# A change to a kernel

A Trainium2 kernel in raw Bass. Each change is traced through the code before it is run; then its result is given, and at the end why.

## The inputs

From the reference program:

~~~python
kernel_name = 'mk_decoder_postln_d1_seqx_r8_3322b9'
~~~

The reference program's inputs, by name, type and shape:

~~~text
x: float32 [8, 256, 128]
ctx_1024: float32 [8, 256, 128]
L0_attn_Wq: float32 [128, 128]
L0_attn_bq: float32 [128]
L0_attn_Wk: float32 [128, 128]
L0_attn_bk: float32 [128]
L0_attn_Wv: float32 [128, 128]
L0_attn_bv: float32 [128]
L0_attn_Wo: float32 [128, 128]
L0_attn_bo: float32 [128]
L0_xattn_Wq: float32 [128, 8]
L0_xattn_bq: float32 [8]
L0_xattn_Wout: float32 [128, 128]
L0_xattn_bout: float32 [128]
L0_ffn_Wg: float32 [8, 128]
L0_ffn_W1: float32 [8, 128, 512]
L0_ffn_W2: float32 [8, 256, 128]
~~~

## The kernel

This version passes the check below. Parts that the changes do not touch are left out, as marked.

~~~python
from contextlib import ExitStack
import concourse.bass as bass
from concourse import mybir
F32 = mybir.dt.float32
F32R = mybir.dt.float32r
F16 = mybir.dt.float16
I32 = mybir.dt.int32
U32 = mybir.dt.uint32
ALU = mybir.AluOpType
ACT = mybir.ActivationFunctionType
AX = mybir.AxisListType
P = 128
B, S, D = 8, 256, 128
N = B * S
NT = N // P
# ... lines 16 to 18 left out
E, K2 = 8, 2
FF = 256
CAP = N * K2 * 5 // 4 // E
NBLK = CAP // P
DENSE = 2
SPARSE = E - DENSE
LN_EPS = 1e-5
ATT_EPS = 1e-6
ROW = D + E + 2
FAR = 8192
LOW = -3.0e38
STRIDE = 2048
AWAY = SPARSE * STRIDE
ROUND128 = float(3 << 29)
# ... lines 33 to 36 left out
T_ID, T_HEAD, T_SCALE, T_DESC, T_TOK, T_COL, T_BASE, T_TRI, T_NEG, T_END = (
    0, 128, 272, 280, 288, 304, 334, 342, 470, 598)
S_ANY, S_MASK, S_END = 0, 128, 136
RSQRT_SEED = float(0x5F1FFFF9)
RSQRT_A, RSQRT_B = 0.703952253, 0.703952253 * 2.38924456
RSQRT_OPS = 8
# ... lines 43 to 47 left out
class Order:
    def __init__(self, eng, sem):
        self.eng, self.sem, self.n = eng, sem, 0
    def mark(self, ins):
        self.n += 1
        ins.then_inc(self.sem, 1)
        return self.n
    def wait(self, n):
        self.eng.wait_ge(self.sem, n)
    def done(self, ins):
        self.n += 1
        ins.then_inc(self.sem, 1)
        self.eng.wait_ge(self.sem, self.n)
def units():
    dense = [(e, 4 * g, 4) for g in range(NT // 4) for e in range(DENSE)]
    sparse = [(e, b0, n) for e in range(DENSE, E) for b0, n in ((0, 3), (3, 2))]
    return dense, sparse
def decoder_layer(nc, xt, xr, ctxt, weights, vectors, tables, sel, tok, dft, idft, w1, w2, out):
    ctx = ExitStack()
    with ctx:
        def sb(name, shape, dt=F32):
            return ctx.enter_context(nc.sbuf_tensor(name, shape, dt))
        def sem(name):
            return ctx.enter_context(nc.semaphore(name))
# ... lines 72 to 78 left out
        tab = sb("tab", [P, T_END])
# ... lines 80 to 85 left out
        ident = tab[:, T_ID:T_ID + P]
# ... lines 87 to 97 left out
        negmean = sb("negmean", [P, 1])
# ... lines 99 to 110 left out
        mv = sb("mv", [P, NT, 2])
        var = sb("var", [P, NT])
        rs = sb("rs", [P, NT])
        ra = sb("ra", [P, NT])
        nmr = sb("nmr", [P, NT])
        x1 = sb("x1", [P, NT, D])
# ... lines 117 to 141 left out
        ssq = sb("ssq", [P, NT])
        H = NT // 2
        x2g = sb("x2g", [P, NT, ROW])
        x2Th = sb("x2Th", [P, 2, 4 * P], F32R)
        x2Tl = sb("x2Tl", [P, 2, 4 * P], F32R)
        lg = sb("lg", [P, NT, E])
        eq = sb("eq", [P, NT, E])
        wt = sb("wt", [P, NT, E])
        best = sb("best", [P, 2, NT])
        code = sb("code", [P, 2, NT])
        oh = sb("oh", [P, NT, 2, E])
# ... lines 153 to 159 stand in the diff
        ohs = sb("ohs", [P, NT, 2, E])
        slot = sb("slot", [P, NT, 2])
        near = sb("near", [P, NT, 2])
        nrow = sb("nrow", [P, NT, 2])
        col = sb("col", [P, NT, 2])
        hot_row = ctxT[:, :].bitcast(F16).rearrange("p (t k s) -> p t k s", k=2, s=P)
        hot_col = sb("hot_col", [P, NT, 2, NCOL], F16)
        gidx = sb("gidx", [P, NCOL], U32)
        xe = sb("xe", [P, SPARSE, NBLK, ROW])
        upper = sb("upper", [P, SPARSE, NBLK])
        idx = sb("idx", [P, SPARSE, NBLK], U32)
# ... lines 171 to 173 left out
        ye = [y[:, :, :].rearrange("p t d -> p (t d)")[:, 0:SPARSE // 2 * NBLK * D].rearrange(
            "p (s b d) -> p s b d", s=SPARSE // 2, b=NBLK) for y in (x, x1)]
        dacc = r
        lower = ctxT[:, :].rearrange("p (t d) -> p t d", d=D)
        higher = x2g[:, :, 0:D]
        res = xT[:, :].rearrange("p (t d) -> p t d", d=D)
        bank = [ctx.enter_context(nc.psum_tensor(f"bank{i}", [P, 512], F32)) for i in range(8)]
        pqk = [bank[i][:, :].rearrange("p (a n) -> p a n", a=2) for i in (0, 7)]
        pv = bank[1][:, 0:2 * VX].rearrange("p (t n) -> p t n", t=2)
        pkT = bank[2][:, 0:S].rearrange("p (t n) -> p t n", t=2)
        pnum = bank[3][:, :].rearrange("p (t n) -> p t n", t=2)
        poT = bank[4][:, 0:S]
        py = bank[5][:, 0:2 * VX].rearrange("p (t n) -> p t n", t=2)
        pkk = bank[6][:, 0:D + HEADS]
        pkc = bank[7][:, 0:P].rearrange("p (b t c) -> p t b c", t=2, b=B)
        pqb, pcen, pwox = (bank[4][:, S + FC * i:S + FC * (i + 1)] for i in range(3))
        pxo, pbx = bank[4][:, 304:304 + E + D], bank[4][:, 0:E + D]
        pkf = bank[0][:, P:2 * P].rearrange("p (a n) -> p a n", a=2)
        pqf = bank[1][:, 0:P].rearrange("p (a n) -> p a n", a=2)
        pcorr = bank[3][:, 0:S]
        prT = bank[4][:, 0:P].rearrange("p (n h) -> p n h", h=2)
        pod = bank[0][:, 0:D]
        psd = bank[3][:, S:S + E]
        pr2 = [bank[i][:, :].rearrange("p (t d) -> p t d", d=D) for i in (5, 6, 7, 2)]
        pog = bank[1][:, P:P + NT * E].rearrange("p (t e) -> p t e", e=E)
        ppos = bank[3][:, 0:NT * E].rearrange("p (t e) -> p t e", e=E)
        pidx = bank[2][:, 0:NCOL]
        pT = bank[5]
        pT2 = [bank[4], bank[5], bank[5], bank[5]]
        pH = [bank[0], bank[1], bank[3], bank[4]]
        pY = [bank[6][:, :].rearrange("p (t n) -> p t n", n=D), bank[7][:, :].rearrange("p (t n) -> p t n", n=D)]
        ld_w = sem("ld_w")
# ... lines 206 to 211 stand in the diff
        ld_dft = sem("ld_dft")
        ld_w1 = sem("ld_w1")
        ld_moe = sem("ld_moe")
        W1_high = sem("W1_high")
        W1_split = sem("W1_split")
        x2T_high = sem("x2T_high")
        x2T_split = sem("x2T_split")
        xeT_split = sem("xeT_split")
        sums_begun = sem("sums_begun")
        consts_set = sem("consts_set")
        xe_set = sem("xe_set")
# ... lines 223 to 236 left out
        num_raw = sem("num_raw")
        o_ready = sem("o_ready")
        oT_raw = sem("oT_raw")
        oT_copied = sem("oT_copied")
        y_raw = sem("y_raw")
        y_summed = sem("y_summed")
        one_set = sem("one_set")
        fold_raw = sem("fold_raw")
        fold_copied = sem("fold_copied")
        cen_raw = sem("cen_raw")
        cen_ready = sem("cen_ready")
# ... lines 248 to 254 stand in the diff
        kf_scaled = sem("kf_scaled")
        qc_ready = sem("qc_ready")
        qf_raw = sem("qf_raw")
        spec_ready = sem("spec_ready")
        corr_raw = sem("corr_raw")
        top_ready = sem("top_ready")
        c_exp = sem("c_exp")
        xf_ready = sem("xf_ready")
        rT_raw = sem("rT_raw")
        x2T_raw = sem("x2T_raw")
        pair_ready = sem("pair_ready")
# ... lines 266 to 270 left out
        mean_set = sem("mean_set")
        rT_ready = sem("rT_ready")
        sd_raw = sem("sd_raw")
        od_raw = sem("od_raw")
        od_copied = sem("od_copied")
        spread_ready = sem("spread_ready")
        og_raw = sem("og_raw")
        O_raw = [sem(f"O_raw{g}") for g in range(4)]
        squared = sem("squared")
        x2_scale = sem("x2_scale")
        x2_set = [sem(f"x2_set{g}") for g in range(4)]
        diff_ready = sem("diff_ready")
# ... lines 283 to 288 stand in the diff
        cols_ready = sem("cols_ready")
        inverse_raw = sem("inverse_raw")
        gidx_ready = sem("gidx_ready")
        x2_stored = sem("x2_stored")
        upper_ready = sem("upper_ready")
        placed_lower = sem("placed_lower")
        placed_upper = sem("placed_upper")
        xeT_raw = sem("xeT_raw")
        xeT_high = sem("xeT_high")
        h_raw = sem("h_raw")
        h_gelu = sem("h_gelu")
# ... lines 300 to 307 left out
        norm3_ready = sem("norm3_ready")
        out_dve = sem("out_dve")
        out_act = sem("out_act")
        out_stored = sem("out_stored")
        dense, sparse = units()
        every = dense + sparse
        DLAG = 2
        def sparse_unit(u):
            return u - len(dense)
        block = ctx.enter_context(nc.Block())
        @block.sync
# ... lines 319 to 331 stand in the diff
            sp.dma_start(tok16[:, :, :], tok.rearrange("p (t c) -> p t c", c=NCOL)).then_inc(ld_tok, 16)
            sp.dma_start(selb, sel[:, S_END:].rearrange("p (b s) -> p b s", b=B)).then_inc(ld_sel, 16)
            sp.dma_start(W1[:, :, :], w1.rearrange("e d f -> d e f")).then_inc(ld_w1, 16)
            sp.dma_start(W2[:, :, :, :], w2.rearrange("e (c f) d -> f e c d", f=P)).then_inc(ld_moe, 16)
            sp.wait_ge(xe_set, 1)
            sp.dma_start(sum_d.rearrange("(p n) d -> p (n d)", p=P),
# ... lines 338 to 343 stand in the diff
                             x2g[:, 4 * g:4 * g + 4, :]).then_inc(x2_stored, 16)
            sp.wait_ge(placed_lower, 16 * NBLK * (SPARSE - 1))
            for h in range(2):
                sp.dma_start(lower[:, H * h:H * (h + 1), :],
                             sum_d[0:N, :].rearrange("(p t) d -> p t d", p=P)[:, H * h:H * (h + 1), :]
                             ).then_inc(ld_lower[h], 16)
            sp.wait_ge(placed_upper, 16 * NBLK)
            for g in range(4):
                sp.dma_start(higher[:, 4 * g:4 * g + 4, :],
                             sum_d[N:2 * N, :].rearrange("(p t) d -> p t d", p=P)[:, 4 * g:4 * g + 4, :]
                             ).then_inc(ld_upper[g], 16)
            for g in range(4):
                sp.wait_ge(out_dve, g + 1)
                sp.wait_ge(out_act, g + 1)
                sp.dma_start(out[512 * g:512 * (g + 1), :].rearrange("(t p) d -> p t d", p=P),
                             res[:, 4 * g:4 * g + 4, :]).then_inc(out_stored, 16)
            sp.wait_ge(out_stored, 64)
        @block.tensor
        def _(pe):
            def keep_warm(n, into=bank[6]):
                for _ in range(n):
                    nc.tensor.matmul(into[:, :].rearrange("p (a n) -> p a n", a=4), ones16[:, :], ones16[:, :].unsqueeze(1).broadcast_to([P, 4, P]),
                                     start=True, stop=True)
# ... lines 367 to 381 left out
            def turn_k(b):
                pe.wait_ge(qk_phi, b + 1)
                if b == 0:
                    pe.wait_ge(ld_tab, 16)
# ... lines 386 to 426 left out
            def project_ctx(b):
# ... lines 428 to 430 left out
                for t in range(2):
                    j = 2 * b + t
                    last = nc.tensor.matmul(bank[7][:, XC * j:XC * j + NCTX], ctxT[:, P * j:P * (j + 1)],
# ... lines 434 to 441 left out
            def centre():
                pe.wait_ge(one_set, 1)
                nc.tensor.matmul(pcen, negmean[:, 0:1].broadcast_to([P, P]), W[:, W_XQ:W_XQ + FC], start=True, stop=True
                                 ).then_inc(cen_raw, 1)
            def fold():
                pe.wait_ge(cen_ready, 1)
                nc.tensor.matmul(pqb, W[:, W_BO:W_BO + 1].broadcast_to([P, P]), W[:, W_C:W_C + FC], start=True, stop=True
                                 ).then_inc(fold_raw, 1)
            def fold_o():
                pe.wait_ge(ld_w2, 16)
                pe.wait_ge(fold_copied, 1)
                pe.wait_ge(mean_set, 1)
                nc.tensor.matmul(pwox, W[:, W_OR:W_OR + D], W[:, W_C:W_C + FC], start=True, stop=True)
                nc.tensor.matmul(pxo, W[:, W_XT:W_XT + D], W[:, W_C + XC:W_C + FC + D], start=True, stop=True)
# ... lines 456 to 462 stand in the diff
                t = 2 * (b % 2)
                last = nc.tensor.matmul(pr2[b // 2][:, t:t + 2, :], selb[:, b, :], od[:, :].unsqueeze(1).broadcast_to([P, 2, D]),
                                        start=False, stop=True, skip_group_check=True)
                if b % 2:
                    last.then_inc(O_raw[b // 2], 1)
            pe.wait_ge(consts_set, 1)
            keep_warm(8)
            pe.wait_ge(ld_w, 16)
            centre()
            for i in range(ROUNDS):
# ... lines 473 to 502 left out
            keep_warm(2)
# ... lines 504 to 507 left out
            keep_warm(5, bank[2])
            pe.wait_ge(qc_ready, 1)
            spectrum(pqf, qc).then_inc(qf_raw, 1)
            keep_warm(1, bank[2])
            pe.wait_ge(spec_ready, 1)
            nc.tensor.matmul(pcorr, s1[:, 0:1].broadcast_to([P, P]), inv[:, 0, :], start=True, stop=False)
            pe.wait_ge(spec_ready, 2)
            nc.tensor.matmul(pcorr, s2[:, 0:1].broadcast_to([P, P]), inv[:, 1, :], start=False, stop=True).then_inc(corr_raw, 1)
            nc.tensor.matmul(pog.rearrange("p t e -> p (t e)"), ident, lg[:, :, :].rearrange("p t e -> p (t e)"), start=True, stop=False,
                             skip_group_check=True)
            pe.wait_ge(y_summed, B)
# ... lines 519 to 525 stand in the diff
            for h in range(2):
                for a in range(2):
                    last = nc.tensor.matmul(prT[:, :, h], inv[:, a, P * h:P * (h + 1)], xf[:, a, :],
# ... lines 529 to 551 stand in the diff
                nc.tensor.matmul(ppos, ones16[:, :], base16[:, :].unsqueeze(1).broadcast_to([P, NT, E]), start=True, stop=False,
                                 skip_group_check=True)
                nc.tensor.matmul(ppos, tri16[:, :], m16[:, :, :], start=False, stop=False, skip_group_check=True)
                for i in range(NT - 1):
                    last = nc.tensor.matmul(ppos[:, i + 1:NT, :], ones16[:, :], m16[:, i:i + 1, :].broadcast_to([P, NT - 1 - i, E]),
                                            start=False, stop=(i == NT - 2), skip_group_check=True)
                last.then_inc(pos_raw, 1)
            def inverse(tiles, n):
                if tiles[0] == 0:
                    pe.wait_ge(x2_set[3], 1)
                    pe.wait_ge(cols_ready, 1)
# ... lines 563 to 569 left out
            def turn_x2(i):
# ... lines 571 to 575 left out
                for t in range(4):
                    last = nc.tensor.transpose(pT2[i][:, P * t:P * (t + 1)], x2g[:, 4 * i + t, 0:D], ident)
                last.then_inc(x2T_raw, 1)
            def up(u):
# ... lines 580 to 587 left out
                for f, h in enumerate((0, 2, 1, 3)):
                    if u == 0 and h == 2:
                        pe.wait_ge(keep_ready, 1)
# ... lines 591 to 610 left out
            def turn_xe(u):
# ... lines 612 to 616 left out
                for t in range(n):
                    last = nc.tensor.transpose(pT[:, P * t:P * (t + 1)], xe[:, e - DENSE, b0 + t, 0:D], ident)
                last.then_inc(xeT_raw, 1)
            ranks()
            keep_warm(14, bank[0])
            turn_x2(0)
            keep_warm(4, bank[0])
# ... lines 624 to 650 left out
        def _(act):
# ... lines 652 to 674 left out
            act.wait_ge(one_set, 1)
# ... lines 676 to 679 left out
                    qk_part(i, 0)
                if 3 <= i <= B + 2:
                    copy_oT(i - 3)
                if 1 <= i <= B:
                    copy_kT(i - 1)
                if i < B:
                    qk_part(i, 1)
                if B <= i <= B + 1:
                    high_w1(i - B)
            def norm1(g):
                act.wait_ge(norm1_ready, 1)
# ... lines 691 to 701 stand in the diff
                scaled(one[:, 0, :], 0, c)
# ... lines 703 to 717 stand in the diff
                act.wait_ge(O_raw[g], 1)
                for t in range(4):
                    last = nc.scalar.activation(x2g[:, 4 * g + t, 0:D], pr2[g][:, t, :], ACT.Square, accum_out=ssq[:, 4 * g + t:4 * g + t + 1])
                last.then_inc(squared, 1)
            def norm2(g):
                act.wait_ge(x2_scale, 1)
                for t in range(4):
                    last = nc.scalar.activation(x2g[:, 4 * g + t, 0:D], pr2[g][:, t, :], ACT.Copy, scale=rs[:, 4 * g + t:4 * g + t + 1])
                last.then_inc(x2_set[g], 1)
            def norm(to, tiles, count, n, done):
                act.wait_ge(count, n)
                for t in tiles:
                    last = nc.scalar.activation(to(t), r[:, t, :], ACT.Identity, scale=rs[:, t:t + 1], bias=nmr[:, t:t + 1])
                last.then_inc(done, 1)
            def high_x2T(i):
                act.wait_ge(x2T_raw, i + 1)
                if i >= 2:
                    act.wait_ge(h_raw, 4 * DENSE * (i - 1))
                nc.scalar.activation(x2Th[:, i % 2, :], pT2[i][:, :], ACT.Copy).then_inc(x2T_high, 1)
            def gates():
                act.wait_ge(diff_ready, 1)
                nc.scalar.activation(th[:, :], gd[:, :], ACT.Tanh, scale=0.5).then_inc(gate_tanh, 1)
# ... lines 740 to 755 left out
            gates()
# ... lines 757 to 777 left out
                if u + 1 < len(every):
                    copy_xe(u + 1)
                gelu(u)
            for g in range(4):
                norm(lambda t: res[:, t, :], range(4 * g + NORM3_DVE[g], 4 * g + 4), norm3_ready, g // 2 + 1, out_act)
        @block.gpsimd
        def _(pool):
            order = Order(pool, pool_o)
            nc.gpsimd.memset(ones16[:, :], 1.0).then_inc(consts_set, 1)
            nc.gpsimd.memset(negmean[:, :], -1.0 / D)
            nc.gpsimd.memset(one[:, :], 1.0).then_inc(one_set, 1)
# ... lines 789 to 795 stand in the diff
                                        vec[:, V_O:V_O + D].unsqueeze(1).broadcast_to([P, 2, D]), ALU.add).then_inc(xbias, 1)
            nc.gpsimd.tensor_tensor(W[:, W_CC:W_CC + D], ident, negmean[:, 0:1].broadcast_to([P, D]), ALU.add).then_inc(mean_set, 1)
            pool.wait_ge(ld_x, 16)
# ... lines 799 to 814 stand in the diff
                for b in range(b0, b0 + n):
                    nc.gpsimd.indirect_dma_start(
                        xe[:, s, b, :], None, x2_d[:, :],
                        bass.IndirectOffsetOnAxis(ap=gidx[:, NBLK * s + b:NBLK * s + b + 1], axis=0),
                        bounds_check=N - 1, oob_is_err=False).then_inc(gathered[sparse_unit(u)], 16)
            def add_rows(u):
                e, b0, n = every[u]
                s = e - DENSE
                pool.wait_ge(idx_ready, s + 1)
                pool.wait_ge(ye_taken, u + 1)
                for b in range(b0, b0 + n):
                    nc.gpsimd.indirect_dma_start(
# ... lines 827 to 833 stand in the diff
            for u in range(len(dense), len(every)):
                gather(u)
            for u in range(len(dense), len(every)):
                add_rows(u)
            for g in (2, 3):
                pool.wait_ge(lower_summed, g + 1)
                pool.wait_ge(ld_upper[g], 16)
                nc.gpsimd.tensor_tensor(r[:, 4 * g:4 * g + 4, :], r[:, 4 * g:4 * g + 4, :],
                                        higher[:, 4 * g:4 * g + 4, :], ALU.add).then_inc(summed_pool, 1)
        @block.vector
        def _(dve):
            order = Order(dve, dve_o)
            tt, ts, stt = nc.vector.tensor_tensor, nc.vector.tensor_scalar, nc.vector.scalar_tensor_tensor
            def bias_v(b):
# ... lines 848 to 852 left out
                tt(v[:, b % 4, :, HEADS:], pv, vec[:, V_V:V_V + VX].unsqueeze(1).broadcast_to([P, 2, VX]),
                   ALU.add).then_inc(v_biased, 1)
            def phi_qk(b):
# ... lines 856 to 859 left out
                stt(phi[:, b % 2, :, :], qke[:, b % 2, :, :], 1.0, qkr[:, b % 2, :, :], ALU.min, ALU.add).then_inc(qk_phi, 1)
            def mask_kk(b):
                dve.wait_ge(kk_raw, b + 1)
                if b == 0:
                    dve.wait_ge(ld_tab, 16)
                if b >= 2:
                    dve.wait_ge(num_raw, b - 1)
                tt(kvm[:, b % 2, HEADS:], pkk[:, HEADS:], tab[:, T_HEAD + HEADS:T_HEAD + HEADS + D], ALU.mult)
                stt(kvm[:, b % 2, 0:HEADS], pkk[:, 0:HEADS], ATT_EPS, tab[:, T_HEAD:T_HEAD + HEADS],
                    ALU.add, ALU.mult).then_inc(kk_masked, 1)
            def normaliser(b):
                dve.wait_ge(num_raw, b + 1)
                return order.mark(ts(z0[:, :, :], pnum[:, :, 0:HEADS], ATT_EPS, None, ALU.add))
            def normaliser_inverse(after):
                order.wait(after)
                return order.mark(nc.vector.reciprocal(z1[:, :, :], z0[:, :, :]))
            def normalise(b, after):
                if b >= 2:
                    dve.wait_ge(oT_raw, b - 1)
                order.wait(after)
                tt(o[:, b % 2, :, :].rearrange("p t (h c) -> p t h c", c=DK),
                   pnum[:, :, HEADS:HEADS + D].rearrange("p t (h c) -> p t h c", c=DK),
                   z1[:, :, :].unsqueeze(3).broadcast_to([P, 2, HEADS, DK]), ALU.mult).then_inc(o_ready, 1)
            def residual1(b):
# ... lines 884 to 886 left out
                tt(r[:, j:j + 2, :], py[:, :, 0:D], x[:, j:j + 2, :], ALU.add)
                dve.wait_ge(v_biased, b + 1)
                tt(qr[:, j:j + 2, :], py[:, :, D:], v[:, b % 4, :, HEADS + D:], ALU.add).then_inc(y_summed, 1)
            def statistics(t0, t1, count, n):
                dve.wait_ge(count, n)
                for t in range(t0, t1):
                    last = nc.vector.bn_stats(stats[:, t, :], r[:, t, :])
                return order.mark(last)
            def moments(t0, t1, after):
                order.wait(after)
                for t in range(t0, t1):
                    last = nc.vector.bn_aggr(mv[:, t, :], stats[:, t, :])
                return order.mark(last)
            def rsqrt_step(k, t0, t1, after, done=None, of_sums=False):
                v, y, a = var[:, t0:t1], rs[:, t0:t1], ra[:, t0:t1]
                order.wait(after)
                if k == 0 and of_sums:
                    ins = ts(v, ssq[:, t0:t1], 1.0 / D, LN_EPS, ALU.mult, ALU.add)
                elif k == 0:
                    ins = ts(v, mv[:, t0:t1, 1:2].rearrange("p t o -> p (t o)"), LN_EPS, None, ALU.add)
                elif k == 1:
                    ins = ts(y.bitcast(I32), v.bitcast(I32), -0.5, RSQRT_SEED, ALU.mult, ALU.add)
                elif k == 2:
                    ins = stt(a, y, -RSQRT_A, y, ALU.mult, ALU.mult)
                elif k == 4:
                    ins = stt(y, a, RSQRT_B, y, ALU.add, ALU.mult)
                elif k == 5:
                    ins = stt(a, y, -0.5, y, ALU.mult, ALU.mult)
                elif k == 7:
                    ins = stt(y, a, 1.5000003, y, ALU.add, ALU.mult)
                else:
                    ins = tt(a, a, v, ALU.mult)
                if done:
                    ins.then_inc(done, 1)
                    return None
                return order.mark(ins)
            def shift(t0, t1, after):
                order.wait(after)
                return stt(nmr[:, t0:t1], mv[:, t0:t1, 0:1].rearrange("p t o -> p (t o)"), -1.0, rs[:, t0:t1],
                           ALU.mult, ALU.mult)
            def apply_norm(to, t):
                return ts(to(t), r[:, t, :], mv[:, t, 0:1], rs[:, t:t + 1], ALU.subtract, ALU.mult)
            def centre():
                dve.wait_ge(cen_raw, 1)
                tt(W[:, W_C:W_C + FC], W[:, W_XQ:W_XQ + FC], pcen, ALU.add).then_inc(cen_ready, 1)
# ... lines 932 to 934 left out
            def split_w1(e):
                dve.wait_ge(W1_high, e + 1)
                tt(W1l[:, e, :], W1[:, e, :], W1h[:, e, :].bitcast(F32), ALU.subtract).then_inc(W1_split, 1)
# ... lines 938 to 945 left out
            order.done(nc.vector.memset(top2[:, :], LOW))
            stats_n, moments_n = 0, 0
            for i in range(ROUNDS):
# ... lines 949 to 958 left out
                    bias_v(i)
                if 1 <= i <= B:
                    mask_kk(i - 1)
                if i == B - 1:
                    phi_qk(i)
                if 3 <= i <= B + 2:
                    residual1(i - 3)
                if i < B - 1:
                    phi_qk(i)
                if 3 <= i <= B + 2:
# ... lines 969 to 975 stand in the diff
            rs_n = moments_n
            for k in range(RSQRT_OPS):
                rs_n = rsqrt_step(k, 0, NT, rs_n)
                if k == 0:
                    dve.wait_ge(kc_raw, B)
                    tt(kc[:, :, :].rearrange("p t (b c) -> p t b c", c=XC), pkc,
                       vec[:, V_XQ:V_XQ + XC].unsqueeze(1).unsqueeze(1).broadcast_to([P, 2, B, XC]), ALU.add).then_inc(kc_ready, 1)
            shift(0, NT, rs_n).then_inc(norm1_ready, 1)
            order.done(tt(qm[:, :, 0:XC], qr[:, :, 0:XC], rs[:, :].unsqueeze(2).broadcast_to([P, NT, XC]), ALU.mult))
            tt(lg[:, :, :], qr[:, :, XC:], rs[:, :].unsqueeze(2).broadcast_to([P, NT, E]), ALU.mult)
            tt(qc[:, :, :].rearrange("p t (b c) -> p b t c", c=XC), qm[:, :, 0:XC].rearrange("p (b t) c -> p b t c", t=2),
               vec[:, V_XQ:V_XQ + XC].unsqueeze(1).unsqueeze(1).broadcast_to([P, B, 2, XC]), ALU.add).then_inc(qc_ready, 1)
# ... lines 988 to 991 left out
            nc.vector.tensor_tensor_reduce(
                out=junk[:, 0:P], in0=qf, in1=k1[:, :, :].rearrange("p a n -> p (a n)"), scale=1.0, scalar=0.0,
                op0=ALU.mult, op1=ALU.add, accum_out=s1[:, :]).then_inc(spec_ready, 1)
            nc.vector.tensor_tensor_reduce(
                out=junk2[:, 0:P], in0=qf, in1=k2[:, :, :].rearrange("p a n -> p (a n)"), scale=1.0, scalar=0.0,
                op0=ALU.mult, op1=ALU.add, accum_out=s2[:, :]).then_inc(spec_ready, 1)
            dve.wait_ge(corr_raw, 1)
            order.done(nc.vector.max(top1[:, :], pcorr))
            order.done(nc.vector.match_replace(corr1[:, :], top1[:, :], pcorr, LOW))
            ts(ntop[:, :], top1[:, 0:1], -1.0, None, ALU.mult).then_inc(top_ready, 1)
            order.done(nc.vector.max(top2[:, 16 - TOPK:24 - TOPK], corr1[:, :]))
            order.done(nc.vector.match_replace(corr2[:, :], top2[:, 0:8], corr1[:, :], LOW))
            dve.wait_ge(c_exp, 1)
            order.done(stt(cw[:, :], corr2[:, :], LOW, cexp[:, :], ALU.is_equal, ALU.mult, accum_out=csum[:, :]))
            nc.vector.tensor_tensor_reduce(out=junk[:, :], in0=cw[:, :], in1=inv[:, 0, :], scale=1.0, scalar=0.0,
                                           op0=ALU.mult, op1=ALU.add, accum_out=wa[:, :])
            order.done(nc.vector.tensor_tensor_reduce(out=junk2[:, :], in0=cw[:, :], in1=inv[:, 1, :], scale=1.0, scalar=0.0,
                                                      op0=ALU.mult, op1=ALU.add, accum_out=wb[:, :]))
            dve.wait_ge(kf_scaled, 2)
            order.done(ts(xf[:, :, :], va[:, :, :], wa[:, 0:1], None, ALU.mult))
            stt(xf[:, :, :], vb[:, :, :], wb[:, 0:1], xf[:, :, :], ALU.mult, ALU.add).then_inc(xf_ready, 1)
            crec_n = order.mark(nc.vector.reciprocal(crec[:, :], csum[:, :]))
            split_w1(1)
            dve.wait_ge(rT_raw, 1)
            order.wait(crec_n)
            ts(rT[:, :, :].rearrange("p b (c h) -> p (b c) h", h=2), prT, crec[:, 0:1], None, ALU.mult).then_inc(rT_ready, 1)
            def gating(u):
                e, t0, n = every[u]
                for c in range(2):
# ... lines 1021 to 1024 left out
                    tt(hT[:, u % NH, c, 0:P * n], pH[2 + c][:, 0:P * n], gel[:, c, 0:P * n], ALU.mult).then_inc(h_ready, 1)
            def spread_scores():
                dve.wait_ge(ld_sel, 32)
                dve.wait_ge(sd_raw, 1)
                tt(spread[:, :, :], psd.unsqueeze(1).broadcast_to([P, B, E]),
                   pick_t[:, S_MASK:S_MASK + B].unsqueeze(2).broadcast_to([P, B, E]), ALU.mult).then_inc(spread_ready, 1)
            def pick(k, of):
                order.done(nc.vector.tensor_reduce(best[:, k, :], of, AX.X, ALU.max))
                order.done(tt(eq[:, :, :], of, best[:, k, :].unsqueeze(2).broadcast_to([P, NT, E]), ALU.is_equal))
                order.done(tt(wt[:, :, :], eq[:, :, :], desc, ALU.mult))
                order.done(nc.vector.tensor_reduce(code[:, k, :], wt[:, :, :], AX.X, ALU.max))
                return tt(oh[:, :, k, :], desc, code[:, k, :].unsqueeze(2).broadcast_to([P, NT, E]), ALU.is_equal)
            def slots_and_scale():
# ... lines 1038 to 1067 stand in the diff
                   col[:, :, :].rearrange("p t k -> p (t k)").unsqueeze(2).broadcast_to([P, 2 * NT, NCOL]),
                   ALU.is_equal).then_inc(cols_set, 1)
            def weigh_cols():
                dve.wait_ge(cols_set, 1)
                dve.wait_ge(ld_tok, 16)
                hot = hot_col[:, :, :, :].rearrange("p t k c -> p (t k) c")
                tt(hot, hot, tok16[:, :, :], ALU.mult).then_inc(cols_ready, 1)
            def rows(t0):
                tt(hot_row[:, t0:t0 + 4, :, :].rearrange("p t k s -> p (t k) s"),
                   neg16[:, :].unsqueeze(1).broadcast_to([P, 8, P]),
                   nrow[:, t0:t0 + 4, :].rearrange("p t k -> p (t k)").unsqueeze(2).broadcast_to([P, 8, P]),
                   ALU.is_equal).then_inc(rows_ready, 1)
            def split_x2T(i):
                dve.wait_ge(x2T_high, i + 1)
                if i >= 2:
                    dve.wait_ge(h_raw, 4 * DENSE * (i - 1))
                tt(x2Tl[:, i % 2, :], pT2[i][:, :], x2Th[:, i % 2, :].bitcast(F32), ALU.subtract
                   ).then_inc(x2T_split, 1)
            def split_xeT(u):
# ... lines 1087 to 1091 left out
                tt(xeTl[:, u % 2, 0:P * n], pT[:, 0:P * n], xeTh[:, u % 2, 0:P * n].bitcast(F32), ALU.subtract
                   ).then_inc(xeT_split, 1)
            def take_dense(u):
                e, t0, n = every[u]
                dve.wait_ge(ye_raw, u + 1)
                dve.wait_ge(gates_ready, 1)
# ... lines 1098 to 1100 left out
                for t in range(n):
                    j = t0 + t
                    base = x2g[:, j, 0:D] if e == 0 else dacc[:, j, :]
                    last = stt(dacc[:, j, :], pY[u % 2][:, t, :], x2g[:, j, D + e:D + e + 1], base, ALU.mult, ALU.add)
                last.then_inc(ye_taken, 1)
            def take_sparse(u):
                e, b0, n = every[u]
                s = e - DENSE
                if b0 == 0:
                    for k in range(2):
                        dve.wait_ge(gathered[sparse_unit(u) + k], 16 * every[u + k][2])
                    ts(upper[:, s, :], xe[:, s, :, D + E + 1], float(E - e), float(N), ALU.is_equal, ALU.mult
                       ).then_inc(upper_ready, 1)
                    dve.wait_ge(upper_ready, s + 1)
                    stt(idx[:, s, :], xe[:, s, :, D + E], float(FAR), upper[:, s, :], ALU.add, ALU.add
                        ).then_inc(idx_ready, 1)
                dve.wait_ge(ye_raw, u + 1)
                tt(ye[s // 3][:, s % 3, b0:b0 + n, :], pY[u % 2][:, 0:n, :],
                   xe[:, s, b0:b0 + n, D + e:D + e + 1].broadcast_to([P, n, D]), ALU.mult).then_inc(ye_taken, 1)
            desc = tab[:, T_DESC:T_DESC + E].unsqueeze(1).broadcast_to([P, NT, E])
            spread_scores()
            dve.wait_ge(og_raw, 1)
            order.done(pick(0, pog))
            order.done(stt(lg[:, :, :], oh[:, :, 0, :], LOW, pog, ALU.mult, ALU.add))
            order.done(pick(1, lg[:, :, :]))
# ... lines 1126 to 1133 stand in the diff
            for t in range(4, NT, 4):
                rows(t)
            dve.wait_ge(inverse_raw, 1)
            ts(gidx[:, :], pidx, float(N), None, ALU.add).then_inc(gidx_ready, 1)
            gating(0)
            split_x2T(1)
            gating(1)
            gating(2)
            take_dense(0)
            gating(3)
            split_x2T(2)
# ... lines 1145 to 1167 left out
            def norm3(g):
                for t in range(4 * g, 4 * g + NORM3_DVE[g]):
                    ins = apply_norm(lambda t: res[:, t, :], t)
                ins.then_inc(out_dve, 1)
            def bn3(t):
                dve.wait_ge(summed_dve if t < H else summed_pool, t % H // 4 + 1)
                return order.mark(nc.vector.bn_stats(stats[:, t, :], r[:, t, :]))
            dve.wait_ge(ye_taken, len(every))
            for g in range(4):
                if g % 2 == 0:
                    dve.wait_ge(ld_lower[g // 2], 16)
                tt(r[:, 4 * g:4 * g + 4, :], dacc[:, 4 * g:4 * g + 4, :], lower[:, 4 * g:4 * g + 4, :], ALU.add
                   ).then_inc(lower_summed, 1)
            for g in range(2):
                dve.wait_ge(lower_summed, g + 1)
                dve.wait_ge(ld_upper[g], 16)
                tt(r[:, 4 * g:4 * g + 4, :], r[:, 4 * g:4 * g + 4, :], higher[:, 4 * g:4 * g + 4, :], ALU.add
# ... lines 1185 to 1188 left out
            for k in range(RSQRT_OPS):
# ... lines 1190 to 1194 left out
            for k in range(RSQRT_OPS):
# ... lines 1196 to 1201 left out
def kernel(x, ctx_1024, L0_attn_Wq, L0_attn_bq, L0_attn_Wk, L0_attn_bk, L0_attn_Wv, L0_attn_bv, L0_attn_Wo,
# ... lines 1203 to 1215 left out
    tab = np.zeros((P, T_END), np.float32)
    tab[:, T_ID:T_ID + P] = np.eye(P)
    tab[:, T_HEAD:T_HEAD + HEADS] = p // DK == np.arange(HEADS)[None]
    tab[:, T_HEAD + HEADS:T_HEAD + HEADS + D] = p // DK == np.arange(D)[None] // DK
# ... lines 1220 to 1222 left out
    for i, c in enumerate([scale * mean, scale * rest * mean, -scale * rest * mean, scale * (1 - rest) * mean,
                           scale, scale * rest, -scale * rest, scale * (1 - rest)]):
        tab[:, T_SCALE + i] = c
    tab[:, T_DESC:T_DESC + E] = E - np.arange(E)
    tab[:, T_TOK:T_TOK + NT] = NT * p + np.arange(NT)[None] - FAR
    tab[:, T_COL:T_COL + NCOL] = STRIDE * (np.arange(NCOL) // NBLK) + P * (np.arange(NCOL) % NBLK)
    tab[:, T_BASE:T_BASE + E] = np.where(np.arange(E) < DENSE, AWAY, STRIDE * (np.arange(E) - DENSE)) / P
    tab[:, T_TRI:T_TRI + P] = p < np.arange(P)[None]
    tab[:, T_NEG:T_NEG + P] = -np.arange(P)
# ... lines 1232 to 1243 left out
    arrays = {
        "xt": np.ascontiguousarray(xr.T), "xr": xr, "ctxt": np.ascontiguousarray(a(ctx_1024).reshape(N, D).T),
        "weights": np.ascontiguousarray(weights), "vectors": vectors, "tables": tab, "sel": sel, "tok": tok16,
# ... lines 1247 to 1256 left out
~~~

## The check

Each version is built for the chip and then run in the instruction-level simulator with its race detector on. The run must end, and the outputs must be finite and agree with the reference within bounds. A version can fail by a data race, a semaphore race, a deadlock, NaN or inf, wrong values, a read of memory that it has not written, or a refusal by the build. The simulator fills memory that was never written with NaN and refuses most reads of bytes that still belong to an earlier tile.

## Change 1, to the kernel above

~~~diff
--- before.py
+++ after.py
@@ -153,7 +153,7 @@
         m16 = sb("m16", [P, NT, E], F16)
         gd = sb("gd", [P, NT])
         th = sb("th", [P, NT])
-        part = sb("part", [P, NT])
+        half = sb("half", [P, NT, E])
         side = sb("side", [P, NT, E])
         gate = sb("gate", [P, NT, E])
         keep = sb("keep", [P, NT, DENSE])
@@ -206,6 +206,7 @@
         ld_w2 = sem("ld_w2")
         ld_vec = sem("ld_vec")
         ld_tab = sem("ld_tab")
+        ld_tab2 = sem("ld_tab2")
         ld_xT = [sem(f"ld_xT{i}") for i in range(4)]
         ld_x = sem("ld_x")
         ld_ctx = sem("ld_ctx")
@@ -248,7 +249,7 @@
         wox_raw = sem("wox_raw")
         wox_copied = sem("wox_copied")
         norm1_ready = sem("norm1_ready")
-        x1_act = sem("x1_act")
+        x1_set = [sem(f"x1_set{g}") for g in range(4)]
         kc_raw = sem("kc_raw")
         kc_ready = sem("kc_ready")
         kf_raw = sem("kf_raw")
@@ -283,6 +284,7 @@
         gate_tanh = sem("gate_tanh")
         keep_ready = sem("keep_ready")
         code_set = sem("code_set")
+        tok_set = sem("tok_set")
         gates_ready = sem("gates_ready")
         rows_ready = sem("rows_ready")
         cols_set = sem("cols_set")
@@ -319,13 +321,14 @@
         def _(sp):
             sp.dma_start(xT[:, 0:512], xt[:, 0:512]).then_inc(ld_xT[0], 16)
             sp.dma_start(vec[:, 0:V_XG], vectors.partition_broadcast(P)).then_inc(ld_vec, 16)
-            sp.dma_start(tab[:, :], tables).then_inc(ld_tab, 16)
+            sp.dma_start(tab[:, 0:T_SCALE], tables[:, 0:T_SCALE]).then_inc(ld_tab, 16)
             sp.dma_start(W[:, W_O:W_XG], weights[:, W_O:W_XG]).then_inc(ld_w2, 16)
             sp.dma_start(xT[:, 512:1024], xt[:, 512:1024]).then_inc(ld_xT[1], 16)
             sp.dma_start(x[:, :, :], xr.rearrange("(t p) d -> p t d", p=P)).then_inc(ld_x, 16)
             for i in range(2, 4):
                 sp.dma_start(xT[:, 512 * i:512 * (i + 1)], xt[:, 512 * i:512 * (i + 1)]).then_inc(ld_xT[i], 16)
             sp.dma_start(ctxT[:, :], ctxt).then_inc(ld_ctx, 16)
+            sp.dma_start(tab[:, T_SCALE:], tables[:, T_SCALE:]).then_inc(ld_tab2, 16)
             sp.dma_start(fwd[:, :, :], dft).then_inc(ld_dft, 16)
             sp.dma_start(inv[:, :, :], idft).then_inc(ld_dft, 16)
             sp.dma_start(pick_t[:, :], sel[:, 0:S_END]).then_inc(ld_sel, 16)
@@ -338,6 +341,7 @@
                          xe[:, :, :, :].rearrange("p s b d -> p (s b d)")[:, 0:2 * NT * D]).then_inc(sums_begun, 16)
             sp.wait_ge(gates_ready, 1)
             sp.wait_ge(code_set, 1)
+            sp.wait_ge(tok_set, 1)
             for g in (0, 3, 1, 2):
                 sp.wait_ge(x2_set[g], 1)
                 sp.dma_start(x2_d.rearrange("(p t) d -> p t d", p=P)[:, 4 * g:4 * g + 4, :],
@@ -456,7 +460,7 @@
                 nc.tensor.matmul(pbx, W[:, W_BX:W_BX + 1].broadcast_to([P, P]), W[:, W_C + XC:W_C + FC + D],
                                  start=True, stop=True).then_inc(wox_raw, 1)
             def add_x1(g, t0, t1):
-                pe.wait_ge(x1_act, 2 * g + (t1 + 1) // 2)
+                pe.wait_ge(x1_set[g], (t1 + 1) // 2)
                 nc.tensor.matmul(pr2[g][:, t0:t1, :], ident, x1[:, 4 * g + t0:4 * g + t1, :], start=(t0 == 0), stop=False,
                                  skip_group_check=True)
             def expand(b):
@@ -519,7 +523,8 @@
             add_x1(0, 0, 4)
             keep_warm(3, bank[2])
             add_x1(1, 0, 4)
-            keep_warm(3, bank[2])
+            keep_warm(1, bank[2])
+            add_x1(2, 0, 4)
             pe.wait_ge(kf_scaled, 2)
             nc.tensor.matmul(pod, ident, vec[:, V_XO:V_XO + D], start=True, stop=False, skip_group_check=True)
             pe.wait_ge(xf_ready, 1)
@@ -529,23 +534,20 @@
                                             start=(a == 0), stop=(a == 1))
             last.then_inc(rT_raw, 1)
             nc.tensor.matmul(psd, ident, vec[:, V_XG:V_XG + E], start=True, stop=False, skip_group_check=True)
-            add_x1(2, 0, 2)
+            add_x1(3, 0, 2)
             pe.wait_ge(rT_ready, 1)
             rT_rows = rT[:, :, :].rearrange("p b k -> p (b k)")
             nc.tensor.matmul(psd, rT_rows, W[:, W_XG:W_XG + E], start=False, stop=True, skip_group_check=True).then_inc(sd_raw, 1)
             nc.tensor.matmul(pod, rT_rows, W[:, W_XO:W_XO + D], start=False, stop=True, skip_group_check=True).then_inc(od_raw, 1)
-            add_x1(2, 2, 4)
+            add_x1(3, 2, 4)
             pe.wait_ge(ld_sel, 32)
             pe.wait_ge(spread_ready, 1)
             nc.tensor.matmul(pog.rearrange("p (b t) e -> p b t e", t=2), pick_t[:, S_ANY:S_ANY + P],
                              spread[:, :, :].unsqueeze(2).broadcast_to([P, B, 2, E]), start=False, stop=True,
                              skip_group_check=True).then_inc(og_raw, 1)
             pe.wait_ge(od_copied, 1)
-            for b in range(6):
+            for b in range(B):
                 expand(b)
-            add_x1(3, 0, 4)
-            expand(6)
-            expand(7)
             def ranks():
                 pe.wait_ge(pair_ready, 1)
                 pe.wait_ge(consts_set, 2)
@@ -691,11 +693,12 @@
                 for t in range(4 * g, 4 * g + 4):
                     ins = nc.scalar.activation(x1[:, t, :], r[:, t, :], ACT.Identity, scale=rs[:, t:t + 1], bias=nmr[:, t:t + 1])
                     if t % 2:
-                        ins.then_inc(x1_act, 1)
+                        ins.then_inc(x1_set[g], 1)
             def scale_k(part):
                 def scaled(to, a, c, n=P):
                     return nc.scalar.activation(to, pkf[0:n, a, :], ACT.Copy, scale=tab[0:n, T_SCALE + c:T_SCALE + c + 1])
                 act.wait_ge(kf_raw, 1)
+                act.wait_ge(ld_tab2, 16)
                 one, two, c = (k1, k2, 0) if part == 0 else (va, vb, 4)
                 last_n = order.mark(scaled(two[:, 1, :], 0, c + (1 if part == 0 else 2)))
                 scaled(two[:, 0, :], 1, c + (2 if part == 0 else 1))
@@ -703,15 +706,13 @@
                 scaled(one[:, 1, :], 1, c + 1)
                 order.wait(last_n)
                 scaled(two[0:1, 1, :], 1, c + 3, 1).then_inc(kf_scaled, 1)
-            norm1_first = 2
             scale_k(0)
-            for g in range(norm1_first):
-                norm1(g)
+            norm1(0)
+            norm1(1)
             act.wait_ge(top_ready, 1)
             nc.scalar.activation(cexp[:, :], pcorr, ACT.Exp, bias=ntop[:, 0:1]).then_inc(c_exp, 1)
             scale_k(1)
-            for g in range(norm1_first, 4):
-                norm1(g)
+            norm1(3)
             act.wait_ge(od_raw, 1)
             nc.scalar.activation(od[:, :], pod, ACT.Copy).then_inc(od_copied, 1)
             def squares(g):
@@ -789,7 +790,6 @@
             nc.gpsimd.memset(v[:, :, :, 0:HEADS], 1.0).then_inc(ones_set, 1)
             nc.gpsimd.memset(xe[:, :, :, :], 0.0).then_inc(xe_set, 1)
             pool.wait_ge(ld_tab, 16)
-            order.done(nc.gpsimd.tensor_copy(x2g[:, :, D + E:D + E + 1].rearrange("p t o -> p (t o)"), tab[:, T_TOK:T_TOK + NT]))
             def bias_x(b):
                 j = 2 * b
                 nc.gpsimd.tensor_tensor(x[:, j:j + 2, :], x[:, j:j + 2, :],
@@ -799,16 +799,14 @@
             pool.wait_ge(ld_vec, 16)
             for b in range(B):
                 bias_x(b)
-            def gates():
-                pool.wait_ge(pair_ready, 1)
-                order.done(nc.gpsimd.tensor_tensor(side[:, :, :], oh[:, :, 1, :], oh[:, :, 0, :], ALU.subtract))
-                pool.wait_ge(gate_tanh, 1)
-                order.done(nc.gpsimd.tensor_scalar(part[:, :], th[:, :], 0.5, 0.5, ALU.mult, ALU.add))
-                order.done(nc.gpsimd.tensor_tensor(gate[:, :, :], side[:, :, :], part[:, :].unsqueeze(2).broadcast_to([P, NT, E]), ALU.mult))
-                nc.gpsimd.tensor_tensor(x2g[:, :, D + DENSE:D + E], gate[:, :, DENSE:], oh[:, :, 0, DENSE:], ALU.add)
-                order.done(nc.gpsimd.tensor_tensor(gate[:, :, 0:DENSE], gate[:, :, 0:DENSE], oh[:, :, 0, 0:DENSE], ALU.add))
-                pool.wait_ge(keep_ready, 1)
-                nc.gpsimd.tensor_tensor(x2g[:, :, D:D + DENSE], gate[:, :, 0:DENSE], keep[:, :, :], ALU.mult).then_inc(gates_ready, 1)
+            pool.wait_ge(ld_tab2, 16)
+            nc.gpsimd.tensor_copy(x2g[:, :, D + E:D + E + 1].rearrange("p t o -> p (t o)"), tab[:, T_TOK:T_TOK + NT]).then_inc(tok_set, 1)
+            def norm1(g):
+                pool.wait_ge(norm1_ready, 1)
+                for t in range(4 * g, 4 * g + 4):
+                    ins = nc.gpsimd.tensor_scalar(x1[:, t, :], r[:, t, :], mv[:, t, 0:1], rs[:, t:t + 1], ALU.subtract, ALU.mult)
+                    if t % 2:
+                        ins.then_inc(x1_set[g], 1)
             def gather(u):
                 e, b0, n = every[u]
                 s = e - DENSE
@@ -827,7 +825,7 @@
                         sum_d[:, :], bass.IndirectOffsetOnAxis(ap=idx[:, s, b:b + 1], axis=0),
                         ye[s // 3][:, s % 3, b, :], None, bounds_check=2 * N - 1, oob_is_err=False
                         ).then_inc(placed_upper if e == E - 1 else placed_lower, 16)
-            gates()
+            norm1(2)
             pool.wait_ge(sums_begun, 16)
             pool.wait_ge(gidx_ready, 1)
             pool.wait_ge(x2_stored, 64)
@@ -969,7 +967,8 @@
                     stats_n = statistics(2 * (i - 3), 2 * (i - 3) + 2, y_summed, i - 2)
                 if i == 2:
                     fold_o()
-                if i == 1:
+                if i == B + 2:
+                    dve.wait_ge(ld_tab2, 16)
                     nc.vector.tensor_copy(tri16[:, :], tab[:, T_TRI:T_TRI + P])
                     nc.vector.tensor_copy(neg16[:, :], tab[:, T_NEG:T_NEG + P])
                     nc.vector.tensor_copy(base16[:, :], tab[:, T_BASE:T_BASE + E]).then_inc(consts_set, 1)
@@ -1038,30 +1037,46 @@
                 def step(k):
                     return rsqrt_step(k, 0, NT, scale_n, x2_scale if k == RSQRT_OPS - 1 else None, of_sums=True)
                 scale_n = gd_n
+                dve.wait_ge(pair_ready, 1)
+                side_n = order.mark(tt(side[:, :, :], oh[:, :, 1, :], oh[:, :, 0, :], ALU.subtract))
+                half_n = order.mark(ts(half[:, :, :], m16[:, :, :], 0.5, None, ALU.mult))
+                dve.wait_ge(squared, 4)
+                for k in range(2):
+                    scale_n = step(k)
                 dve.wait_ge(pos_raw, 1)
                 n = order.mark(tt(ohs[:, :, :, :], oh[:, :, :, :], ppos.unsqueeze(2).broadcast_to([P, NT, 2, E]), ALU.mult))
-                dve.wait_ge(squared, 4)
-                scale_n = step(0)
+                scale_n = step(2)
                 order.wait(n)
                 n = order.mark(nc.vector.tensor_reduce(slot[:, :, :].rearrange("p t k -> p (t k)"),
                                                        ohs[:, :, :, :].rearrange("p t k e -> p (t k) e"), AX.X, ALU.add))
-                scale_n = step(1)
+                scale_n = step(3)
+                ts(keep[:, :, :], ppos[:, :, 0:DENSE], float(AWAY + CAP), None, ALU.is_lt).then_inc(keep_ready, 1)
                 order.wait(n)
                 n = order.mark(ts(near[:, :, :], slot[:, :, :], -0.5 * (P - 1), ROUND128, ALU.add, ALU.add))
-                scale_n = step(2)
+                scale_n = step(4)
                 order.wait(n)
                 row_n = order.mark(stt(nrow[:, :, :], near[:, :, :], ROUND128, slot[:, :, :], ALU.subtract, ALU.subtract))
-                scale_n = step(3)
+                scale_n = step(5)
                 n = order.mark(ts(col[:, :, :], near[:, :, :], ROUND128, None, ALU.subtract))
-                scale_n = step(4)
-                ts(keep[:, :, :], ppos[:, :, 0:DENSE], float(AWAY + CAP), None, ALU.is_lt).then_inc(keep_ready, 1)
-                for k in range(5, RSQRT_OPS):
-                    scale_n = step(k)
+                scale_n = step(6)
+                dve.wait_ge(keep_ready, 1)
+                order.wait(side_n)
+                side_n = order.mark(tt(side[:, :, 0:DENSE], side[:, :, 0:DENSE], keep[:, :, :], ALU.mult))
+                scale_n = step(7)
+                order.wait(half_n)
+                half_n = order.mark(tt(half[:, :, 0:DENSE], half[:, :, 0:DENSE], keep[:, :, :], ALU.mult))
                 dve.wait_ge(x2_scale, 1)
                 order.wait(gd_n)
                 tt(gd[:, :], gd[:, :], rs[:, :], ALU.mult).then_inc(diff_ready, 1)
                 order.wait(n)
                 order.wait(row_n)
+                return side_n, half_n
+            def gates(side_n, half_n):
+                dve.wait_ge(gate_tanh, 1)
+                order.wait(side_n)
+                order.done(tt(gate[:, :, :], side[:, :, :], th[:, :].unsqueeze(2).broadcast_to([P, NT, E]), ALU.mult))
+                order.wait(half_n)
+                stt(x2g[:, :, D:D + E], gate[:, :, :], 0.5, half[:, :, :], ALU.mult, ALU.add).then_inc(gates_ready, 1)
             def cols():
                 tt(hot_col[:, :, :, :].rearrange("p t k c -> p (t k) c"),
                    tab[:, T_COL:T_COL + NCOL].unsqueeze(1).broadcast_to([P, 2 * NT, NCOL]),
@@ -1126,8 +1141,9 @@
             tt(m16[:, :, :], oh[:, :, 0, :], oh[:, :, 1, :], ALU.add).then_inc(pair_ready, 1)
             gd_n = order.mark(tt(gd[:, :], best[:, 1, :], best[:, 0, :], ALU.subtract))
             tt(x2g[:, :, D + E + 1], code[:, 0, :], code[:, 1, :], ALU.min).then_inc(code_set, 1)
-            slots_and_scale()
+            side_n, half_n = slots_and_scale()
             cols()
+            gates(side_n, half_n)
             rows(0)
             weigh_cols()
             split_x2T(0)
~~~

### Trace

1. Hunks in order.
- `part` [P,NT] becomes `half` [P,NT,E].
- New semaphores are `ld_tab2`, `tok_set` and `x1_set[0..3]`; `x1_act` goes.
- SP loads `tab` in two pieces, columns 0:272 and 272:598, and waits `tok_set` before storing `x2g`.
- `add_x1` waits `x1_set[g]`. Group 2 (bank 7) moves up, group 3 (bank 2) takes the two split places, and all `expand` calls run together.
- ACT keeps norm1 for groups 0, 1 and 3, and waits `ld_tab2`. Pool takes norm1(2) and the token copy.
- The gate arithmetic leaves Pool for DVE. The `tri16`/`neg16`/`base16` copies move from round 1 to round B+2.
- The rsqrt steps are re-interleaved, and `gates(side_n, half_n)` sits between `cols()` and `rows(0)`.

2. Split table. Which reads fall beyond column 272?
- ident is 0:128. The head mask reaches T_HEAD+HEADS+D, and T_SCALE = 272 lies 144 columns past T_HEAD, so with D = 128 and HEADS at most 16 it stays in piece one, under `ld_tab`.
- T_SCALE columns 272..279 are read by ACT `scale_k`, after `act.wait_ge(ld_tab2, 16)`.
- T_TOK is read by Pool after `pool.wait_ge(ld_tab2, 16)`.
- T_TRI, T_NEG and T_BASE are read by DVE after its wait in round B+2. T_DESC and T_COL are read later on DVE.
- Round B+2 exists, because `residual1(i - 3)` must reach i = 10. The two pieces cover 598 columns without overlap, and each semaphore has one DMA of 16.

3. Can PE's `wait_ge(consts_set, 1)` be met by DVE's increment rather than the one on `ones16`? DVE's copy now comes in round 10, after results PE produced once past that wait. PE's data reached DVE through `kk_raw` and others, so the increment is ordered after the wait. `ranks` waits for 2, and nothing printed before it reads tri16 or base16. The later position is stricter than before.

4. `x1_set` counts.
- norm1(g) increments at odd t, twice per group.
- `add_x1(0,0,4)`, `(1,0,4)` and `(2,0,4)` wait (4+1)//2 = 2.
- `add_x1(3,0,2)` waits (2+1)//2 = 1, and `add_x1(3,2,4)` waits 2.
- Each semaphore has a single producing engine, so a count names exact tiles. The even tile precedes the odd one on the same queue; on Pool each core works on its own partitions in order, and completion joins all cores.

5. Pool norm1(2) operands are x1, r, mv and rs, all fp32 in SBUF, with pointer scalars `mv[:, t, 0:1]` and `rs[:, t:t + 1]`. No PSUM is touched. `norm1_ready` comes from `shift`, which first waits `rs_n`; that chain starts at `moments_n`, after the `y_summed` waits on r. All inputs have landed. The value (r - mean)*rs equals ACT's rs*r + nmr.

6. Are rs, r or mv overwritten while Pool reads? Step 1 of the second rsqrt writes rs. It follows `dve.wait_ge(squared, 4)`. squared = 4 needs every O_raw. O_raw comes from `expand`, behind `add_x1(2,0,4)`, which waited for Pool's second increment. The chain closes. dacc (= r) and the later norm3 writes come after that too.

7. Bank 7 for group 2. pkc and an earlier pqk live there. DVE's pkc read at k == 0 precedes `shift`, hence `norm1_ready`, Pool and PE. ACT's qk work precedes its norm1(0), which PE had already waited for through `add_x1(0,0,4)`. The bank is free.

8. Bank 2 for group 3. Could a warm-up clobber it? The last `keep_warm(1, bank[2])` is issued before `add_x1(2, 0, 4)`, and group 3 starts only after the psd matmul. Nothing printed after that warms bank 2. `add_x1(3,0,2)` has start=True and clears the bits of the whole bank; columns 256..511 are then overwritten by the start=False part, as the Trainium skill's PSUM page gives for a clear bit. `expand(6)` and `expand(7)` accumulate after both halves.

9. Cycles before `expand`. PE waits for Pool norm1(2), which needs only `norm1_ready`, `ld_tab2` and earlier loads. `add_x1(3)` needs ACT past `top_ready` and scale_k(1). DVE gives `top_ready` from pcorr, which PE issued earlier. ACT waits `od_raw` only after norm1(3). There is no cycle.

10. DVE slots. side and m16 inputs are covered by `pair_ready`; side = oh1 - oh0 and half = 0.5*m16, both marked. `squared` needs PE's expands and ACT, neither of which needs `pos_raw`. Steps 0 and 1 run, then ppos is read into ohs. Step 2; slot waits `n`; step 3; keep reads ppos; near waits slot; step 4; nrow waits near; step 5; col reads near, which the nrow wait already covered; step 6. Step 7 increments `x2_scale` and returns None, which no later wait uses.

11. PSUM under the moved keep: PE's later write to bank 3 (h == 2) waits `keep_ready`. The ohs read lies before keep on the same engine and was waited for by the slot reduce. The order holds.

12. In-place updates: side's dense columns wait `keep_ready` and `side_n`, and half's wait `half_n` after the same keep wait. In `gates`, the product waits the new `side_n`, and the final stt waits the product and the new `half_n`. For tanh value t this gives 0.5*t*(oh1-oh0) + 0.5*(oh0+oh1), equal to oh0 + (oh1-oh0)*(0.5*t+0.5). The dense part is multiplied by keep in both terms. The values agree with the old formula.

13. x2g columns: Pool writes D+E, DVE writes D+E+1 and D:D+E, ACT writes 0:D. SP waits `gates_ready`, `code_set`, `tok_set` and `x2_set[g]` before each store. `take_dense` waits `gates_ready`. No writer of the stored row is missed.

14. New blocking point: DVE waits `gate_tanh` before `rows(0)`, `weigh_cols` and `split_x2T(0)`. ACT's gates needs `diff_ready`, which DVE issued earlier. ACT lines 740 to 755, before its `gates()`, are left out. The printed helpers that fit there need O_raw, x2_scale or x2T_raw; `turn_x2(0)` is issued right after `ranks()`, before any inverse. A wait there on a later x2T tile or on rows would close a loop, but no printed line shows one.

15. Space grows by 448 bytes per partition, a small growth whose total cannot be formed. Five semaphores are added net. `part` and `x1_act` have no remaining printed use. The half/m16 operation takes fp16 in and fp32 out in SBUF, which is legal.

16. Weighing: no printed line shows a failure. The riskiest new access is Pool's read of rs, r and mv for group 2 against DVE's later rewrite, closed by `dve.wait_ge(squared, 4)` through `add_x1(2, 0, 4)`. The residual risk is a hang through ACT's unseen order before `gates()`. The forecast is a pass.

Verdict before the run: it passes the check (chance of passing: 87 in 100).

### Result

The version failed with a data race.

~~~text
RaceCondition: Single-core race (core 0)
READ(negmean) without proper synchronization with prior op WRITE(negmean) which is Pool instruction #6, but this READ is only synchronized with Pool instructions through #4.
Prior Instruction I-1473 :  PL Memset out=[dt.float32@negmean_set:[[1, 128], [1, 1]]] mode=Const constant=3154116608 
Current Instruction I-1478 :  PL TensorTensor wait:S[ld_tab]>=16 out=[dt.float32@W_set+420:[[1084, 128], [1, 128]]] in=[dt.float32@tab_set:[[598, 128], [1, 128]], dt.float32@negmean_set:[[1, 128], [0, 128]]] op=AluOpType.add  update:S[mean_set]++1
~~~

## Trying a fix

The message names Pool's `nc.gpsimd.memset(negmean[:, :], -1.0 / D)`, Pool instruction #6, as the write, and Pool's add of `ident` and `negmean` into `W_CC` as the read. The read's printed wait is only `ld_tab` >= 16, a load's semaphore, and its Pool ordering reaches #4. Queue order is no completion wait. Before the change, the `order.done` around the token copy stood between the two: it waited for a Pool instruction later than the memset, and so covered it. The change removed that line and made the copy later with `tok_set`. A repair must restore a completion wait or add an explicit drain. `one_set` is raised by the Pool memset following `negmean`'s, and PE's `centre` already relies on it. The later gathers into `xe` remain ordered through `xe_set` and `sums_begun`.

~~~diff
--- before.py
+++ after.py
@@ -790,4 +790,5 @@
             nc.gpsimd.memset(v[:, :, :, 0:HEADS], 1.0).then_inc(ones_set, 1)
             nc.gpsimd.memset(xe[:, :, :, :], 0.0).then_inc(xe_set, 1)
+            pool.wait_ge(one_set, 1)
             pool.wait_ge(ld_tab, 16)
             def bias_x(b):
~~~

`one_set` reaches 1 only when the memset after `negmean`'s completes, so the wait orders the read of `negmean` after its write. Pool issues that increment before it waits, so no cycle arises and no count or space changes. The remaining risk is a second fault, hidden by this early stop, in Pool's `norm1(2)`, the moved banks, the DVE gate chain or left-out ACT lines. Their printed orderings hold, so a pass is likely. Chance of passing: 88 in 100.

The patched version passed the check.

The run confirms that a wait on `one_set` before the read closes the reported race and that the check finds no second fault behind it; the patched version was not run on a chip. The patch cures the fault with one completion wait and keeps every part of the change. Wrapping the `negmean` memset in `order.done` would be another place.

## Why change 1 failed

The rule comes from the checker's message: program order on Pool does not by itself synchronize a read with an earlier Pool write; a wait on a completion that covers the write does. Before the change, the wait inside `done` protected these lines, though it was written for the token copy.

On a chip (not run) harm is unlikely. Both operands start at partition 0, so each Q7 core reads only what it wrote, and three memsets lie between. The Trainium skill's GPSIMD page warns of partitions that a different core wrote in the preceding Pool instruction.

The trace in hindsight. Step 1 reduced the removed line to "Pool takes norm1(2) and the token copy" and never noted that `order.done` went with it. Pool already had the token copy; what was new was its later place and the missing wait. No later step visited the `mean_set` operation, whose own text is unchanged. Step 2 checked the moved copy only for its new `ld_tab2` wait, and step 13 only for its store to DRAM.

The body of `done` (`self.eng.wait_ge(self.sem, self.n)`), the `negmean` memset and the read below it were all printed. Listing the printed waits left before that read would have shown the gap.

Step 16 named Pool's norm1 reads as the riskiest access and a hang as the residual risk; the patched version passed with both unchanged. Its statement that no printed line shows a failure was false, since the unordered write and read are both printed. The recounts hold: 448 bytes, five net semaphores, and, with `HEADS` at most 16, the head mask ending at or before column 272.

To carry over. When an instruction wrapped in a completion wait is moved or removed, list every later access that the wait ordered: each read of what was written before it, and each overwrite of what was read or written before it. Include accesses on other engines that are ordered only through a semaphore raised after the wait. Check what still orders each one. This holds even when the accessing line is untouched.
